# A change to a kernel

A Trainium2 kernel in raw Bass. Each change is traced through the code before it is run; then its result is given, and at the end why.

## The inputs

The reference program's inputs, by name, type and shape:

~~~text
x: float32 [32, 128, 128]
fside_Bx1x1024x16_0: float32 [32, 1, 128, 16]
cond_1024: float32 [32, 128]
L0_cond_W: float32 [128, 128]
L0_cond_fc_bias: float32 [128]
L0_attn_c: float32 [16, 64, 8]
L0_attn_Wq: float32 [128, 128]
L0_attn_bq: float32 [128]
L0_attn_Wk: float32 [128, 128]
L0_attn_bk: float32 [128]
L0_attn_Wv: float32 [128, 128]
L0_attn_bv: float32 [128]
L0_attn_Wo: float32 [128, 128]
L0_attn_bo: float32 [128]
L0_attn_rel_table: float32 [127, 16]
L0_cond2_W: float32 [128, 256]
L0_cond2_b: float32 [128]
L0_cond2_alpha: float32 [128]
L0_ffn_Wg: float32 [8, 128]
L0_ffn_ln_scale: float32 [8, 128]
L0_ffn_ln_bias: float32 [8, 128]
L0_ffn_W1: float32 [8, 128, 32]
L0_ffn_b1: float32 [8, 32]
L0_ffn_W2: float32 [8, 32, 128]
L0_ffn_b2: float32 [8, 128]
L1_cond_Wx: float32 [128, 512]
L1_cond_Wh: float32 [128, 512]
L1_cond_b: float32 [512]
L1_attn_omega: float32 [64, 64]
L1_attn_wq: float32 [1024, 128]
L1_attn_wk: float32 [1024, 128]
L1_attn_wv: float32 [1024, 128]
L1_attn_wo: float32 [128, 1024]
L1_attn_bo: float32 [128]
L1_cond2_Wx: float32 [128, 512]
L1_cond2_Wh: float32 [128, 512]
L1_cond2_b: float32 [512]
L1_ffn_Wr: float32 [128, 16]
L1_ffn_br: float32 [16]
L1_ffn_W1: float32 [16, 128, 128]
L1_ffn_b1: float32 [16, 128]
L1_ffn_g1: float32 [16, 128]
L1_ffn_be1: float32 [16, 128]
L1_ffn_W2: float32 [16, 128, 128]
L1_ffn_b2: float32 [16, 128]
L2_cond_Wx: float32 [128, 512]
L2_cond_Wh: float32 [128, 512]
L2_cond_b: float32 [512]
L2_attn_W_q: float32 [128, 128]
L2_attn_W_dkv: float32 [128, 32]
L2_attn_W_uk: float32 [32, 128]
L2_attn_W_uv: float32 [32, 128]
L2_attn_W_o: float32 [128, 128]
L2_attn_ln_gamma: float32 [32]
L2_attn_ln_beta: float32 [32]
L2_cond2_W_z: float32 [128, 128]
L2_cond2_U_z: float32 [128, 128]
L2_cond2_C_z: float32 [128, 128]
L2_cond2_b_z: float32 [128]
L2_cond2_W_r: float32 [128, 128]
L2_cond2_U_r: float32 [128, 128]
L2_cond2_C_r: float32 [128, 128]
L2_cond2_b_r: float32 [128]
L2_cond2_W: float32 [128, 128]
L2_cond2_U: float32 [128, 128]
L2_cond2_C: float32 [128, 128]
L2_cond2_b: float32 [128]
L2_ffn_ew: float32 [6, 3]
L2_ffn_act_w: float32 [6]
L2_ffn_We: float32 [20, 128, 128]
L2_ffn_be: float32 [20, 128]
L2_ffn_Wq: float32 [6, 128, 128]
L2_ffn_Wk: float32 [6, 128, 128]
L2_ffn_Wv: float32 [6, 128, 128]
L2_ffn_Wo: float32 [6, 128, 128]
L2_ffn_ln_g: float32 [128]
L2_ffn_ln_b: float32 [128]
L3_cond_weight: float32 [128, 128]
L3_attn_Wq: float32 [128, 128]
L3_attn_Wk: float32 [128, 128]
L3_attn_Wv: float32 [128, 128]
L3_attn_Wo: float32 [128, 128]
L3_cond2_router_W: float32 [256, 8]
L3_cond2_router_bias: float32 [8]
L3_cond2_w1: float32 [128, 256]
L3_cond2_w3: float32 [128, 256]
L3_cond2_w2: float32 [256, 128]
L3_cond2_W1e: float32 [8, 128, 128]
L3_cond2_W2e: float32 [8, 128, 128]
L3_ffn_Wp: float32 [128, 128]
L3_ffn_sim_matrix: float32 [8, 128]
L3_ffn_temperature: float32 []
L3_ffn_W1: float32 [8, 128, 512]
L3_ffn_b1: float32 [8, 512]
L3_ffn_W2: float32 [8, 512, 128]
L3_ffn_b2: float32 [8, 128]
~~~

## The kernel

This version passes the check below. Parts that the changes do not touch are left out, as marked.

~~~python
import math
from contextlib import ExitStack, contextmanager
import numpy as np
import concourse.bass as bass
from concourse import mybir
F32 = mybir.dt.float32
ALU = mybir.AluOpType
ACT = mybir.ActivationFunctionType
AX_X = mybir.AxisListType.X
P = 128
NB = 32
NTOK = NB * P
BANK = 512
CHUNK = 512
# ... lines 15 to 40 left out
class View:
    def __init__(self, tile, pack):
        self.tile, self.at, here = tile, {}, 0
        for name, n in PACKS[pack].items():
            self.at[name] = (here, n)
            here += n
    def __call__(self, name, lo=0, n=None, rows=P, first=0):
        here, width = self.at[name]
        n = width - lo if n is None else n
        return self.tile[first:first + rows, here + lo:here + lo + n]
class Core:
# ... lines 52 to 59 left out
        self.ps = ctx.enter_context(nc.psum_tensor("banks", [P, 8, BANK], F32))
# ... lines 61 to 63 left out
        self.const = View(self.ctile, "const")
    def gate(self, ne):
# ... lines 66 to 70 left out
    before = nc.snapshot_sems()
# ... lines 72 to 87 left out
def low_rank_stage(core, dram, rel):
    nc, w, ps = core.nc, core.pack(0), core.ps
    with stage_scope(nc) as ctx:
# ... lines 91 to 104 left out
            sp.dma_start(core.ctile[:, :], dram["const"]).then_inc(core.loaded["const"], 16)
# ... lines 106 to 140 left out
        def _(dve):
# ... lines 142 to 150 left out
            def split_bias(h):
                done = h * 4
                whole = w("relT").rearrange("p (h q) -> p h q", q=P)[:, tok(h, 1), :]
                parts = [rel[:, k, :].rearrange("p (h q) -> p h q", q=P)[:, tok(h, 1), :] for k in range(3)]
                first, second = left[:, 0, :].unsqueeze(1), left[:, 1, :].unsqueeze(1)
                past(dve, split, done)
                dve.tensor_copy(parts[0], whole).then_inc(split, 1)
                dve.wait_ge(split, done + 1)
                dve.tensor_tensor(first, whole, parts[0], ALU.subtract).then_inc(split, 1)
                dve.wait_ge(split, done + 2)
                dve.tensor_copy(parts[1], first).then_inc(split, 1)
                dve.wait_ge(split, done + 3)
                dve.tensor_tensor(second, first, parts[1], ALU.subtract).then_inc(split, 1)
                dve.wait_ge(split, done + 4)
                dve.tensor_copy(parts[2], second)
# ... lines 166 to 181 left out
def attention_stage(core, name, steps, unroll, heads, cfg, next_load=None):
    nc, ps, const = core.nc, core.ps, core.const
# ... lines 184 to 190 left out
    TOP, OUT, CT, KEYS, BACK = 1, 2, 3, 4, 5
# ... lines 192 to 194 left out
    with stage_scope(nc) as ctx:
# ... lines 196 to 202 left out
        left, nothing = sb("max_left", [P, 16]), sb("max_zero", [P, 16])
        parts, tm, ident16 = [ctx.enter_context(nc.sbuf_tensor(f"{name}_{n}", [P, P], B16))
                              for n in ("max_parts", "max_turned", "ident_half")]
        pick = ctx.enter_context(nc.sbuf_tensor(f"{name}_max_pick", [P, 4, P], B16))
# ... lines 207 to 222 left out
        def own_columns(p, lo, hi):
            if not two:
                wide_ = vt[:, p, :, :].rearrange("q (a h) c -> q a (h c)", a=2)
                cut = lambda a: wide_[:, a, :].rearrange("q (h c) -> q h c", c=32)[:, :, 9 * a + lo:9 * a + hi]
                return [cut(0), cut(1)]
            return [vt[:, p, :, lo:hi]]
        def by_tile(t, lo, hi):
            if not two:
                return t.rearrange("q (h c) -> q h c", c=32)[:, :, 0:18].rearrange(
                    "q h (g c) -> q h g c", c=9)[:, :, :, lo:hi]
            return t.rearrange("q (h c) -> q h c", c=32)[:, :, lo:hi].unsqueeze(2)
# ... lines 234 to 249 left out
        def _(pool):
            pool.memset(parts[:, :], 0.0).then_inc(s["top_set"], 1)
            pool.memset(nothing[:, :], 0.0).then_inc(s["top_set"], 1)
            pool.tensor_copy(ident16[:, :], const("ident")).then_inc(s["top_set"], 1)
            pool.tensor_copy(pick[:, :, :], const("top_pick").unsqueeze(2).broadcast_to([P, 4, P])).then_inc(
# ... lines 255 to 261 left out
            def split_max(st):
                n = st.n
                tops, rest, none = [tile[:, :].rearrange("p (g t) -> p g t", g=4) for tile in (mt, left, nothing)]
                part = [parts[:, :].rearrange("p (g c) -> p g c", g=4)[:, :, 4 * k:4 * k + 4] for k in range(3)]
# ... lines 266 to 269 left out
                pool.tensor_tensor(part[0], tops, none, ALU.add).then_inc(s["split"], 1)
                pool.wait_ge(s["split"], n * 3 + 1)
                pool.tensor_tensor(rest, tops, part[0], ALU.subtract).then_inc(s["split"], 1)
                pool.wait_ge(s["split"], n * 3 + 2)
                pool.tensor_tensor(part[1], rest, none, ALU.add).then_inc(s["split"], 1)
                pool.wait_ge(s["split"], n * 3 + 3)
                pool.tensor_tensor(part[2], rest, part[1], ALU.subtract).then_inc(s["parts_ready"], 1)
# ... lines 277 to 283 left out
        def _(pe):
# ... lines 285 to 341 left out
            def turn_max(st, newest):
# ... lines 343 to 346 left out
                pe.matmul(ps[:, TOP, TOP_AT:TOP_AT + P], parts[:, :], ident16[:, :], start=True, stop=True).then_inc(s["m_done"], 1)
            def shift(st):
                pe.wait_ge(s["m_ready"], st.n + 1)
                for t in range(4):
                    for g in range(4):
                        rows = slice(32 * g, 32 * g + 32)
                        last = pe.matmul(ps[:, KEYS + g, t * P:(t + 1) * P], pick[rows, t, :], tm[rows, :], start=False,
# ... lines 354 to 493 left out
        def _(dve):
# ... lines 495 to 504 left out
            def normalise(st):
# ... lines 506 to 514 left out
                if not two:
                    dve.tensor_tensor(o[:, :].rearrange("p (h g d) -> p h g d", g=2, d=dh), by_tile(turned, 0, dh),
                                      scale.broadcast_to([P, 8, 2, dh]), ALU.mult).then_inc(s["context_ready"], 1)
                else:
                    tiles = turned.rearrange("p (g b r c) -> p g b r c", g=4, b=2, r=2)[:, :, :, :, 0:dh]
                    over = rs[:, :].rearrange("p (g b r) -> p g b r", g=4, b=2).unsqueeze(4)
                    dve.tensor_tensor(o[:, :].rearrange("p (b g r d) -> p g b r d", b=2, g=4, r=2), tiles,
                                      over.broadcast_to([P, 4, 2, 2, dh]), ALU.mult).then_inc(s["context_ready"], 1)
# ... lines 523 to 536 left out
def plain_attention(core, k, rel=None):
    w, const, ps = core.pack(k), core.const, core.ps
    with_bias = rel is not None
    def cfg(nc, ctx, s, name, qt, km, ot):
        src = ctx.enter_context(nc.sbuf_tensor(f"{name}_src", [P, 2, P], F32))
        zero = None if with_bias else ctx.enter_context(nc.sbuf_tensor(f"{name}_zero", [P, 1], F32))
        if with_bias:
            summed = ctx.enter_context(nc.sbuf_tensor(f"{name}_biased", [P, 2, BANK], F32))
            ident16 = ctx.enter_context(nc.sbuf_tensor(f"{name}_ident16", [P, P], mybir.dt.bfloat16))
# ... lines 546 to 573 left out
        def dve_k(dve, st, bank, head_mask):
            n, m = st.n, st.m
            dve.wait_ge(s["qk_done"], n + 1)
            dve.scalar_tensor_tensor(out=km[:, m % 2, :, :], in0=ps[:, bank, P:2 * P].unsqueeze(1).broadcast_to([P, 4, P]),
                                     scalar=bk, in1=head_mask.unsqueeze(2).broadcast_to([P, 4, P]),
# ... lines 579 to 586 left out
        if with_bias:
            def bias_turned(pe, out, g):
                for part in range(3):
                    pe.matmul(out, ident16[:, :], rel[:, part, g * BANK:(g + 1) * BANK].rearrange(
                        "p (t j) -> p t j", t=4), start=(part == 0), stop=False, skip_group_check=True)
            def added(dve, bank, n, g, read):
                here = summed[:, g % 2, :].rearrange("p (t j) -> p t j", t=4)
                past(dve, s["max_ready"], n * 4 + (g - 1))
                dve.tensor_tensor(here, bank, w("rel", g * BANK, BANK).rearrange("p (t j) -> p t j", t=4),
                                  ALU.add).then_inc(read, 1)
                dve.wait_ge(read, n * 4 + (g + 1))
                return here
# ... lines 599 to 601 left out
AHEAD = 4
UNROLL_T = 8
def layer0_attention(core, dram):
    with ExitStack() as ctx:
        rel = ctx.enter_context(core.nc.sbuf_tensor("rel_parts", [P, 3, 16 * P], mybir.dt.bfloat16))
        low_rank_stage(core, dram, rel)
        attention_stage(core, "attn0", NB, 4, 16, plain_attention(core, 0, rel))
def positions(tile, t, n=1):
    return tile[:, :].rearrange("p (b t) -> p t b", t=P)[:, bass.ds(t, n), :]
# ... lines 611 to 618 left out
def in_group(bank, k, gates=1):
    return bank[:, 0:gates * AHEAD * NB].rearrange("p (g t b) -> p g t b", g=gates, t=AHEAD)[:, :, k % AHEAD, :]
FILL, FIRST_FILLS = 7, 28
def fill_clock(pe, core, n, bank=FILL):
# ... lines 623 to 627 left out
    def s(self, offset=0):
        return self.i * WAVE_PERIOD + (self.c + offset)
# ... lines 630 to 633 left out
WAVE_PERIOD, WAVE_LAG, WAVE_FIRST, WAVE_LAST = 16, 32, 44, P - AHEAD
# ... lines 635 to 642 left out
FIRST_LAG, FIRST_KNOWN = 16, 28
def leaky_experts_lstm_stage(core, next_load):
    nc, ps, const = core.nc, core.ps, core.const
    w, v = core.pack(1), core.pack(2)
    NE, NH = 8, 256
    ALL, TURN, OUT = 4, 5, 6
# ... lines 649 to 655 stand in the diff
        ring = sb("leaky_states", [P, WAVE_PERIOD, NB])
        leak, half_b = sb("leak_twice", [P, 1]), sb("half_bias", [P, 1])
        gl, gz, pre_act = (sb(n, [P, 1, NB]) for n in ("leaky_tanh", "gz", "pre_act"))
        rhs = sb("router_centre_hidden", [P, NE + P + NH])
# ... lines 660 to 662 left out
        lg, hot, g = sb("scores", [P, NE]), sb("hot", [P, NE]), sb("gate", [P, P])
        best, first = sb("best", [P, 1]), sb("first", [P, 1])
        sq = sb("square", [P, P + 1])
        var, half_var, inv, part = (sb(n, [P, 1]) for n in ("variance", "half_variance", "inverse", "part"))
# ... lines 667 to 670 left out
        th = sb("gates_tanh", [P, 4, NB])
        og, c2, fc, ic, tc = (sb(n, [P, NB]) for n in ("output_gate", "c_twice", "fc", "ic", "tc"))
        bias_w = sb("bias_parts", [96, P], B16)
        bias_left = sb("bias_left", [4, 2, P])
        bias_half = sb("bias_half", [4, P], B16)
        pick = sb("gate_pick", [96, 4, AHEAD, NB], B16)
        s = {n: sem(n) for n in [
            "leak_ready", "set", "folded", "shifts_done", "centred_done", "rows_done", "halved", "bias_split",
# ... lines 679 to 685 stand in the diff
                return None
            return st.every4(lag)
        def leaky_runs(st, known):
            return not known or st.c < P
        def lstm_runs(st, known):
            return not known or FIRST_LAG <= st.c < FIRST_LAG + P
        def run(eng, body):
            wave_loop(eng, body, FIRST_KNOWN, P - AHEAD, P + FIRST_LAG)
# ... lines 694 to 696 left out
        def leaky_state(st):
            return const("cond").unsqueeze(1) if st.c == 0 else ring[:, (st.c - 1) % WAVE_PERIOD, :].unsqueeze(1)
# ... lines 699 to 702 left out
        def _(pool):
            pool.memset(newton_const[:, 0:1], -0.5).then_inc(s["const_ready"], 1)
            pool.memset(newton_const[:, 1:2], 1.5).then_inc(s["const_ready"], 1)
            pool.wait_ge(s["const_ready"], 2)
            def newton(tile):
# ... lines 708 to 711 left out
                for r in range(3):
                    pool.tensor_tensor(part[:, :], inv[:, :], inv[:, :], ALU.mult).then_inc(s["newton"], 1)
                    pool.wait_ge(s["newton"], at + (4 * r + 2))
                    pool.tensor_tensor(part[:, :], part[:, :], half_var[:, :], ALU.mult).then_inc(s["newton"], 1)
                    pool.wait_ge(s["newton"], at + (4 * r + 3))
                    pool.tensor_tensor(part[:, :], part[:, :], newton_const[:, 1:2], ALU.add).then_inc(s["newton"], 1)
                    pool.wait_ge(s["newton"], at + (4 * r + 4))
                    last = pool.tensor_tensor(inv[:, :], inv[:, :], part[:, :], ALU.mult)
# ... lines 720 to 729 left out
        def _(pe):
            wait_pack(pe, core, 1)
            def leaky_pre(quad, base):
                lo = 2 + quad % 2
                pe.matmul(ps[:, lo, 0:AHEAD * NB].rearrange("p (t b) -> p t b", t=AHEAD), w("WzT"),
                          positions(core.x, base, AHEAD), start=True, stop=False, skip_group_check=True)
# ... lines 736 to 751 stand in the diff
                    pe.wait_ge(s["stored"], st.every4(FIRST_LAG - 4) + 1)
# ... lines 753 to 763 stand in the diff
                past(pe, s["unit_ready"], tile)
                past(pe, s["scores_ready"], tile)
                if st.c == HIDDEN:
                    pe.wait_ge(s["folded"], 15)
# ... lines 768 to 784 left out
            def fold(st):
                if st.c == 1:
                    for e in range(NE):
                        lo = 32 * (e % 4)
                        last = pe.matmul(ps[lo:lo + 32, TURN, e // 4:e // 4 + 1], w("W1", e * 32, 32),
# ... lines 790 to 792 left out
                    pe.matmul(ps[:, ALL, 0:NH], const("center"), scaled[:, :], start=True, stop=True).then_inc(
                        s["centred_done"], 1)
                if st.c == 3:
                    pe.wait_ge(s["folded"], 14)
                    pe.matmul(ps[:, ALL, 0:NH], ones[:, :], diag[:, :], start=True, stop=True).then_inc(
                        s["rows_done"], 1)
            def body(st, known):
                if lstm_runs(st, known):
                    lstm(st)
                if leaky_runs(st, known):
                    leaky(st)
                tile = tile_at(st, HIDDEN, known)
                if tile is not None:
                    hidden(st, tile)
                tile = tile_at(st, TURNED, known)
                if tile is not None:
                    turn(tile)
                tile = tile_at(st, OUTPUT, known)
                if tile is not None:
                    output(tile)
                if not known or 0 <= st.c // 4 * 4 + 4 - FIRST_LAG < P:
# ... lines 814 to 816 left out
                both = leaky_runs(st, known) and lstm_runs(st, known)
                fill_clock(pe, core, FILLS[st.c % 4] if both else 4)
                if known:
                    fold(st)
            pe.wait_ge(core.filled, 1)
            leaky_pre(0, 0)
            fill_clock(pe, core, FIRST_FILLS)
            run(pe, body)
        @block.scalar
        def _(act):
# ... lines 827 to 834 stand in the diff
                               scale=0.5).then_inc(s["leaky_gate_ready"], 1)
            def cell_tanh(st):
                act.wait_ge(s["c_ready"], st.s(1 - FIRST_LAG))
                act.activation(tc[:, :], c2[:, :], ACT.Tanh, scale=0.5).then_inc(s["tc_ready"], 1)
            def leaky_out(st):
                act.wait_ge(s["mixed"], st.s(1))
                act.activation(ring[:, st.c % WAVE_PERIOD, :].unsqueeze(1), pre_act[:, :, :], ACT.Tanh,
# ... lines 842 to 848 left out
                act.activation(lg[:, :], ps[:, ALL, 0:NE], ACT.Copy).then_inc(s["scores_ready"], 1)
            def gelu(tile):
                act.wait_ge(s["turn_done"], tile + 1)
                past(act, s["out_done"], tile)
                act.activation(ht[:, :], ps[:, TURN, 0:NH], ACT.Gelu).then_inc(s["gelu_ready"], 1)
                act.activation(gt[:, :], ps[:, TURN, NH:NH + P], ACT.Copy).then_inc(s["gt_ready"], 1)
            def body(st, known):
                if lstm_runs(st, known):
                    lstm_tanh(st)
                if leaky_runs(st, known):
                    leaky_tanh(st)
                if lstm_runs(st, known):
                    cell_tanh(st)
                if leaky_runs(st, known):
                    leaky_out(st)
                tile = tile_at(st, HIDDEN, known)
                if tile is not None:
                    square(tile)
                tile = tile_at(st, TURNED, known)
# ... lines 868 to 871 left out
        def _(dve):
# ... lines 873 to 880 left out
            dve.memset(pick[:, :, :, :], 0.0).then_inc(s["set"], 1)
# ... lines 882 to 898 left out
                        dve.tensor_scalar(diag[:, j * P:(j + 1) * P], const("ident"), b1[:, j:j + 1], None,
                                          ALU.mult).then_inc(s["folded"], 1)
                if st.c == 3:
                    dve.wait_ge(s["rows_done"], 1)
                    dve.tensor_copy(b1_rows[:, :], ps[:, ALL, 0:NH]).then_inc(s["folded"], 1)
# ... lines 904 to 912 stand in the diff
                    dve.tensor_scalar(v("Wx", 0, 3 * P), v("Wx", 0, 3 * P), 0.5, None, ALU.mult).then_inc(
                        s["halved"], 1)
                    dve.tensor_scalar(v("Wh", 0, 3 * P), v("Wh", 0, 3 * P), 0.5, None, ALU.mult).then_inc(
                        s["halved"], 1)
                if st.c == 11:
# ... lines 918 to 923 left out
                    link(dve.tensor_copy(bias_w[32:36, :], bias_half[:, :]))
                    dve.tensor_copy(bias_w[64:68, :], bias_left[:, 1, :]).then_inc(s["bias_ready"], 1)
            def cell(st):
                dve.wait_ge(s["th_ready"], st.s(1 - FIRST_LAG))
# ... lines 928 to 942 stand in the diff
                dve.wait_ge(s["leaky_gate_ready"], st.s(1))
                dve.scalar_tensor_tensor(out=gz[:, :, :], in0=gl[:, :, :], scalar=1.0, in1=positions(core.x, st.s()),
                                         op0=ALU.add, op1=ALU.mult).then_inc(s["gz_ready"], 1)
            def leaky_mix(st):
                dve.wait_ge(s["gz_ready"], st.s(1))
                past(dve, s["leaky_ready"], st.s())
                dve.scalar_tensor_tensor(out=pre_act[:, :, :], in0=leaky_state(st), scalar=leak[:, :],
# ... lines 950 to 972 left out
            def units(tile):
# ... lines 974 to 980 left out
                dve.tensor_tensor(um[:, :].rearrange("p (e h) -> p e h", e=NE),
                                  u[:, :].rearrange("p (e h) -> p e h", e=NE),
                                  g[:, 0:NE].unsqueeze(2).broadcast_to([P, NE, 32]), ALU.mult).then_inc(
                    s["masked_ready"], 1)
            def store(tile):
                dve.wait_ge(s["out_done"], tile + 1)
                xs = positions(core.x, tile * 4, AHEAD)
                dve.tensor_tensor(xs, ps[:, OUT, 0:P].rearrange("p (t b) -> p t b", t=AHEAD), xs, ALU.add).then_inc(
                    s["stored"], 1)
            def body(st, known):
                lstm = lstm_runs(st, known)
                if lstm:
                    cell(st)
                if leaky_runs(st, known):
                    leaky_gate(st)
                if lstm:
                    state(st)
                if leaky_runs(st, known):
                    leaky_mix(st)
                tile = tile_at(st, ROUTED, known)
                if tile is not None:
                    sums(tile)
                    route(tile)
# ... lines 1004 to 1013 left out
def lstm_experts_lstm_stage(core, dram):
    nc, ps, const = core.nc, core.ps, core.const
# ... lines 1016 to 1019 left out
    STATE, SIDE, HBANK, TURN, OUT = 2, 3, 4, 6, 7
    HSRC, GSRC, KEPT = 14, 20, WAVE_LAG + AHEAD + 3
    NEWTON, ROUTING = 11, 16
    FOLD, FOLD_BIAS = (3, 7, 4, 5), 3
    HALF = P // 2
    I32 = mybir.dt.int32
    B16 = mybir.dt.bfloat16
    gates = core.gate(NE)
    with stage_scope(nc) as ctx:
        sb = lambda n, shape, t=F32: ctx.enter_context(nc.sbuf_tensor(f"wave_{n}", shape, t))
        sem = lambda n: nc.alloc_semaphore("wave_" + n)
        th = sb("gates_tanh", [P, 4, HALF])
        c2, fc, ic = (sb(n, [P, HALF]) for n in ("c_twice", "fc", "ic"))
        tc, hb = (sb(n, [P, 2, HALF]) for n in ("tc", "state_by_batch"))
        ring = sb("states", [P, 2, WAVE_PERIOD, NB])
        xq = sb("inputs", [P, 2, 2, AHEAD * NB])
# ... lines 1036 to 1038 left out
        pick = sb("group_pick", [96, P], B16)
# ... lines 1040 to 1046 left out
        g = sb("gate", [P, 2, P])
# ... lines 1048 to 1051 left out
        half_var, inv, part = (sb(n, [P, 2, 4]) for n in ("half_variance", "inverse", "part"))
# ... lines 1053 to 1060 left out
        s = {n: sem(n) for n in [
            "halved", "bias_split", "bias_ready", "z_done", "th_ready", "parts", "c_ready", "tc_ready",
            "batch_ready", "turned_ready", "h_ready", "c_set", "fold_done", "folded", "split", "rows_done", "rows_ready",
            "source_ready", "x_later", "x_earlier", "kept", "g_ready",
            "logits_done", "lg_ready", "route", "dist_tanh", "gates_ready", "gt_done", "gt_ready",
            "h_done", "square_ready", "summed", "eps_ready", "const_ready", "guess_ready", "newton",
# ... lines 1067 to 1076 left out
        def group_at(st, part, known):
            if known and not ROUTE <= st.c - part < ROUTE + P:
                return None
            return st.group(ROUTE) if (st.c - ROUTE) % WAVE_PERIOD == part else None
# ... lines 1081 to 1093 left out
        def _(pool):
            pool.memset(newton_const[:, 0, :], -0.5).then_inc(s["const_ready"], 1)
            pool.memset(newton_const[:, 1, :], 1.5).then_inc(s["const_ready"], 1)
            pool.memset(unit[:, :], 1.0).then_inc(s["const_ready"], 1)
            pool.wait_ge(s["const_ready"], 3)
            unit_quad = unit[:, :].unsqueeze(2).broadcast_to([P, AHEAD, NB])
            def input_quad(j, time, parity):
                xs = positions(core.x, time, AHEAD)
                pool.tensor_tensor(xq[:, j, parity, :].rearrange("p (t b) -> p t b", t=AHEAD), xs,
                                   unit_quad, ALU.mult).then_inc(s["x_earlier" if j else "x_later"], 1)
            def inputs(st, known):
                past(pool, s["z_done"], st.s())
# ... lines 1106 to 1110 left out
            def keep(time, m):
                states = ring[:, 0, 4 * m:4 * m + 4, :]
                pool.tensor_tensor(positions(core.a, time, AHEAD), states, unit_quad, ALU.mult).then_inc(s["kept"], 1)
            def source(st, tile):
                m = (st.c - HSRC) // 4 % 4
                pool.wait_ge(s["h_ready"], tile * 4 + 4)
                states = ring[:, 1, 4 * m:4 * m + 4, :]
                pool.tensor_tensor(src[:, m, :].rearrange("p (t b) -> p t b", t=AHEAD), states,
                                   unit_quad, ALU.mult).then_inc(s["source_ready"], 1)
            def tile_gates(tile, m, group):
# ... lines 1121 to 1123 left out
                pool.tensor_copy(g[:, m, 0:NE].unsqueeze(1), gates[:, tok(tile, 1), :]).then_inc(s["g_ready"], 1)
            def newton(n, q):
                m, at = q % 2, n * NEWTON
                hv, y, z = half_var[:, m, :], inv[:, m, :], part[:, m, :]
# ... lines 1128 to 1149 left out
            def body(st, known):
# ... lines 1151 to 1159 left out
                if tile is not None:
                    pool.wait_ge(s["h_ready"], st.s(-3))
# ... lines 1162 to 1171 left out
            pool.wait_ge(s["h_ready"], P + WAVE_LAG)
            keep(P - AHEAD, 3)
        @block.tensor
        def _(pe):
            wait_pack(pe, core, 3)
            def bias(st, known):
                early = known and st.c + 1 < WAVE_LAG
                if known and st.c + 1 in (0, WAVE_LAG):
                    pe.wait_ge(s["halved"], 3 if early else 6)
                    pe.wait_ge(s["bias_ready"], 4 if early else 5)
                pe.matmul(ps[:, (st.c + 1) % 2, :], pick[0:68, :], bias_w[0:68, int(early), :].unsqueeze(
                    1).broadcast_to([68, 2, 4 * HALF]), start=True, stop=False, skip_group_check=True)
            def gates_part(st, j, half, state, name):
                lo, at = NB * (2 * half + j), st.c // 2 % 2 * 4 * HALF
                return pe.matmul(ps[lo:lo + NB, st.c % 2, at:at + 4 * HALF].rearrange(
                    "p (g f) -> p g f", g=4), state, half_of(packs[j], name, half), start=False,
                    stop=name == "Wh", skip_group_check=True)
            def inputs(st, known):
# ... lines 1190 to 1196 left out
                for half in range(2):
                    for j in js:
                        gates_part(st, j, half, xq[:, j, parity, k * NB:(k + 1) * NB], "Wx")
            def recurrent(st, known):
                past(pe, s["h_ready"], st.s())
# ... lines 1202 to 1206 left out
                last.then_inc(s["z_done"], 1)
# ... lines 1208 to 1319 left out
        def _(act):
# ... lines 1321 to 1335 left out
            def gate_tanh(st):
                at = st.c // 2 % 2 * 4 * HALF
                act.wait_ge(s["z_done"], st.s(1))
                act.activation(th[:, :, :], ps[:, st.c % 2, at:at + 4 * HALF].rearrange("p (g f) -> p g f", g=4),
                               ACT.Tanh).then_inc(s["th_ready"], 1)
            def cell_tanh(st):
                act.wait_ge(s["c_ready"], st.s(1))
                for half in range(2):
                    rows = slice(half * HALF, (half + 1) * HALF)
                    last = act.activation(tc[rows, half, :], c2[rows, :], ACT.Tanh, scale=0.5)
                last.then_inc(s["tc_ready"], 1)
            def state(st, known):
# ... lines 1348 to 1353 left out
                act.activation(ring[:, :, st.c % WAVE_PERIOD, :], ps[:, STATE, 0:2 * NB].rearrange(
                    "p (j b) -> p j b", j=2), ACT.Copy).then_inc(s["h_ready"], 1)
# ... lines 1356 to 1360 left out
            def distance(group):
                act.wait_ge(s["route"], group * ROUTING + 12)
                act.activation(dist[:, :], dist[:, :], ACT.Tanh, scale=0.5).then_inc(s["dist_tanh"], 1)
# ... lines 1364 to 1383 left out
        def _(dve):
            def prepare(j, k):
                wait_pack(dve, core, k)
                v, done = packs[j], 0 if j == 1 else 3
                dve.tensor_scalar(v("Wx", 0, 3 * P), v("Wx", 0, 3 * P), 0.5, None, ALU.mult).then_inc(s["halved"], 1)
# ... lines 1389 to 1408 left out
                dve.tensor_copy(bias_w[64:68, j, :], bias_left[:, 1, j, :]).then_inc(s["bias_ready"], 1)
            dve.memset(bias_w[:, :, :], 0.0).then_inc(s["c_set"], 1)
            dve.memset(pick[:, :], 0.0).then_inc(s["c_set"], 1)
# ... lines 1412 to 1419 left out
            for base in (0, 32, 64):
                dve.tensor_copy(pick[base:base + 4, :], const("gate_pick", rows=4)).then_inc(s["bias_ready"], 1)
# ... lines 1422 to 1449 left out
            def cell(st):
                dve.wait_ge(s["th_ready"], st.s(1))
                past(dve, s["c_ready"], st.s())
                dve.scalar_tensor_tensor(out=fc[:, :], in0=th[:, 1, :], scalar=1.0, in1=c2[:, :], op0=ALU.add,
                                         op1=ALU.mult).then_inc(s["parts"], 1)
                dve.scalar_tensor_tensor(out=ic[:, :], in0=th[:, 0, :], scalar=1.0, in1=th[:, 3, :], op0=ALU.add,
                                         op1=ALU.mult).then_inc(s["parts"], 1)
                dve.wait_ge(s["parts"], st.s(1) * 2)
                dve.scalar_tensor_tensor(out=c2[:, :], in0=fc[:, :], scalar=0.5, in1=ic[:, :], op0=ALU.mult,
                                         op1=ALU.add).then_inc(s["c_ready"], 1)
            def state(st):
                dve.wait_ge(s["tc_ready"], st.s(1))
                dve.scalar_tensor_tensor(out=hb[:, :, :], in0=th[:, 2:3, :].broadcast_to([P, 2, HALF]), scalar=1.0,
                                         in1=tc[:, :, :], op0=ALU.add, op1=ALU.mult).then_inc(s["batch_ready"], 1)
            def logits(tile):
                dve.wait_ge(s["logits_done"], tile + 1)
                dve.tensor_tensor(lg[:, tok(tile, 1), :], ps[:, SIDE, 0:NE].unsqueeze(1), w("br").unsqueeze(1),
                                  ALU.add).then_inc(s["lg_ready"], 1)
            over = lambda t: t[:, :].unsqueeze(2).broadcast_to([P, 4, NE])
            tie = const("tie16").unsqueeze(1).broadcast_to([P, 4, NE])
# ... lines 1470 to 1524 left out
            def units(n, q):
                dve.wait_ge(s["inv_ready"], n + 1)
                past(dve, s["turn_done"], n - 1)
                dve.tensor_tensor(u[:, q % 2, :].rearrange("p (e j) -> p e j", e=4),
                                  ps[:, HBANK + q % 2, :].rearrange("p (e j) -> p e j", e=4),
                                  inv[:, q % 2, :].unsqueeze(2).broadcast_to([P, 4, P]), ALU.mult).then_inc(
                    s["unit_ready"], 1)
            def add(st, n, tile, q):
# ... lines 1533 to 1538 left out
                for j in range(4):
                    e = 4 * q + j
                    y, gate = ps[:, OUT, j * P:(j + 1) * P], g[:, m, e:e + 1]
                    if q == 0:
                        last = dve.tensor_scalar(acc[:, m, j, :], y, gate, None, ALU.mult)
                    else:
                        last = dve.scalar_tensor_tensor(out=acc[:, m, j, :], in0=y, scalar=gate, in1=acc[:, m, j, :],
                                                        op0=ALU.mult, op1=ALU.add)
                last.then_inc(s["y_added"], 1)
            def store(tile):
                dve.wait_ge(s["total_done"], tile + 1)
                xs = positions(core.x, tile * 4, AHEAD)
                dve.tensor_tensor(xs, ps[:, SIDE, 0:P].rearrange("p (t b) -> p t b", t=AHEAD), xs, ALU.add).then_inc(
# ... lines 1552 to 1582 left out
def gru_stage(core, next_load=None):
    nc, w, ps, const = core.nc, core.pack(5), core.ps, core.const
    with stage_scope(nc) as ctx:
# ... lines 1586 to 1590 left out
        (r_done, z_done, cand_done, r_ready, z_ready, rh_ready, cand_ready, zh_ready, rest_ready, zc_ready, h_ready,
         zeroed, cond_done, shift_ready) = map(sem, [
             "r_done", "z_done", "cand_done", "r_ready", "z_ready", "rh_ready", "cand_ready", "zh_ready", "rest_ready",
             "zc_ready", "h_ready", "zeroed", "cond_done", "shift_ready"])
        block = ctx.enter_context(nc.Block())
        R, Z, CAND, COND = 0, 2, 4, 6
        def state(t):
            return start_state[:, :, :] if isinstance(t, int) and t == 0 else positions(core.a, t - 1)
# ... lines 1599 to 1603 left out
        def _(pe):
            wait_pack(pe, core, 5)
            for which, c_w in enumerate(("Cr", "Cz", "C")):
# ... lines 1607 to 1610 left out
            def pre(base, parity, which):
                bank, x_w = ((R, "Wr"), (Z, "Wz"), (CAND, "W"))[which]
                out = ps[:, bank + parity, 0:AHEAD * NB].rearrange("p (t b) -> p t b", t=AHEAD)
                pe.matmul(out, const("ident"), shift[:, which:which + 1, :].broadcast_to([P, AHEAD, NB]), start=True,
# ... lines 1615 to 1617 left out
            def recurrent(k):
                parity, lo = k // AHEAD % 2, k % AHEAD * NB
# ... lines 1620 to 1628 left out
            def step(t, k):
# ... lines 1630 to 1632 left out
                rec(Z, "Uz", zc[:, :, :], True).then_inc(z_done, 1)
# ... lines 1634 to 1649 left out
        def _(act):
            def step(t, k):
# ... lines 1652 to 1654 left out
                act.wait_ge(z_done, t + 1)
                act.activation(z[:, :, :], in_group(ps[:, Z + bank, :], k), ACT.Sigmoid).then_inc(z_ready, 1)
                act.wait_ge(cand_done, t + 1)
                act.activation(cand[:, :, :], in_group(ps[:, CAND + bank, :], k), ACT.Tanh).then_inc(cand_ready, 1)
            time_loop(act, step)
        @block.vector
        def _(dve):
# ... lines 1662 to 1670 left out
            def step(t, k):
# ... lines 1672 to 1682 left out
                dve.tensor_tensor(positions(core.a, t), zc[:, :, :], rest[:, :, :], ALU.add).then_inc(h_ready, 1)
            time_loop(dve, step)
def cells_norm_stage(core):
    nc, w, ps, const = core.nc, core.pack(5), core.ps, core.const
    EACH, TURNED = CHUNK // P, 4
    with stage_scope(nc) as ctx:
# ... lines 1689 to 1729 left out
        def _(pool):
            wait_pack(pool, core, 5)
            for c in range(NCHUNK):
                here = core.x[:, tok(c * CHUNK, CHUNK)]
                pool.tensor_tensor(here, here, w("ln_b").broadcast_to([P, CHUNK]), ALU.add).then_inc(s["beta_added"], 1)
        @block.vector
        def _(dve):
# ... lines 1737 to 1740 left out
            def scale(c):
                dve.wait_ge(s["inv_ready"], c + 1)
                past(dve, s["turned_done"], c - 1)
                dve.tensor_tensor(o[:, c % 2, :, :], ps[:, c % 4, :].rearrange("p (j d) -> p j d", j=EACH),
                                  inv[:, c, :].unsqueeze(2).broadcast_to([P, EACH, P]), ALU.mult).then_inc(
                    s["scaled"], 1)
            def write(c):
                here = core.x[:, tok(c * CHUNK, CHUNK)]
# ... lines 1749 to 1772 left out
def router_stage(core, name, k, src, ne, router, gate_fn, gates, extra=None, act_fn=None, pe_first=None, next_load=None):
    nc, ps = core.nc, core.ps
# ... lines 1775 to 1811 left out
def expert_stage(core, name, k, ne, gates, hidden, out_rhs, depth, rows_of, b2=None, shared=None, finish=None,
                 next_load=None, setup=None, n_hidden=None):
    nc, ps, const = core.nc, core.ps, core.const
    nj = n_hidden
    slots = 2 * max(depth, 1) if depth > 1 else 3
    with stage_scope(nc) as ctx:
# ... lines 1818 to 1821 left out
        g = sb("gate", [P, 4, ne])
        gt = sb("gate_turned", [ne, 4, P])
        s = {n: sem(n) for n in ["g_ready", "gt_done", "gt_ready", "init_done", "h_done", "h_ready", "y_done",
# ... lines 1825 to 1845 left out
        def _(pe):
# ... lines 1847 to 1852 left out
            def one(c):
# ... lines 1854 to 1870 left out
                for e in range(ne):
                    tile, lo, n = rows_of(e)
# ... lines 1873 to 1877 left out
                    pe.wait_ge(s["h_ready"], c * nj + (tile + depth))
# ... lines 1879 to 1891 left out
        def _(act):
            wait_pack(act, core, k)
            users = [max([e for e in range(ne) if first_tile(e) <= j < first_tile(e) + depth]) for j in range(nj)]
            def one(c):
# ... lines 1896 to 1902 left out
                for j in range(nj):
# ... lines 1904 to 1909 left out
                    hidden["act"](act, c, j, j % 2, hs[:, j % slots, :], bufs).then_inc(s["h_ready"], 1)
# ... lines 1911 to 1938 left out
def layer3_gates(core):
    w = core.pack(7)
    def extra(sb, sem):
# ... lines 1942 to 1944 left out
        def pool(pool):
            pool.tensor_copy(core.b[:, :].rearrange("p (b t) -> p b t", t=P),
                             core.const("cond").unsqueeze(2).broadcast_to([P, NB, P])).then_inc(b["cond_ready"], 1)
# ... lines 1948 to 1973 left out
def layer3_experts(core):
    w, ps = core.pack(7), core.ps
# ... lines 1976 to 1989 left out
    def act_first(act, c, b):
        for f in range(2):
            act.wait_ge(b["gate_done"], c * 2 + (f + 1))
            past(act, b["up_ready"], c * 2 + (f - 1))
            act.activation(b["gate"][:, f, :], ps[:, 6, :], ACT.Silu).then_inc(b["gate_ready"], 1)
    def dve_first(dve, c, b):
        for f in range(2):
            dve.wait_ge(b["up_done"], c * 2 + (f + 1))
            dve.wait_ge(b["gate_ready"], c * 2 + (f + 1))
            past(dve, b["s"]["init_done"], c)
            dve.tensor_tensor(b["up"][:, f, :], ps[:, 7, :], b["gate"][:, f, :], ALU.mult).then_inc(b["up_ready"], 1)
# ... lines 2001 to 2016 left out
    w, ps, const = core.pack(7), core.ps, core.const
# ... lines 2018 to 2086 left out
def wide_expert_stage(core, out):
    nc, w, ps, const = core.nc, core.pack(7), core.ps, core.const
    NE, DEPTH = 8, 4
    PER = NE * DEPTH
    OUT, SUM, GTURN = 2, 4, 5
    gates = core.gate(NE)
    with stage_scope(nc) as ctx:
# ... lines 2094 to 2097 left out
        g = sb("gate", [P, 2, 4, NE])
        gt = sb("gate_turned", [P, 2, CHUNK])
        s = {n: sem(n) for n in ["set", "g_ready", "gt_done", "gt_ready", "h_done", "h_ready", "y_done", "y_added",
# ... lines 2101 to 2124 left out
        def _(pe):
# ... lines 2126 to 2131 left out
            def output(c, e):
                past(pe, s["y_added"], c * NE + (e - 1))
                pe.wait_ge(s["h_ready"], c * PER + (e + 1) * DEPTH)
# ... lines 2135 to 2171 left out
        def _(act):
            wait_pack(act, core, 7)
            act.wait_ge(s["set"], 1)
            def one(c, p, first, last):
                for e in range(NE):
                    past(act, s["y_done"], c * NE + (e - 1))
                    for f in range(DEPTH):
                        j = e * DEPTH + f
                        act.wait_ge(s["h_done"], c * PER + (j + 1))
                        act.activation(hs[:, e % 2 * DEPTH + f, :], ps[:, f % 2, :], ACT.Gelu,
                                       bias=w("b1", j, 1)).then_inc(s["h_ready"], 1)
# ... lines 2183 to 2188 left out
        def _(dve):
            def add(c, p, e):
                dve.wait_ge(s["y_done"], c * NE + (e + 1))
                past(dve, s["y_added"], c * NE + e)
                for t in range(4):
                    y, gate = ps[:, OUT + e % 2, t * P:(t + 1) * P], g[:, p, t, e:e + 1]
# ... lines 2195 to 2214 left out
def linear_attention_stage(core, next_load=None):
    nc, w, ps, const = core.nc, core.pack(2), core.ps, core.const
    NJ, DH = 8, 64
    NP = NJ // 2
    QK, VAL, PHI, SCORE, SUMS, OUT = 0, 1, 2, 4, 6, 7
# ... lines 2220 to 2222 left out
    with stage_scope(nc) as ctx:
# ... lines 2224 to 2376 left out
        def _(dve):
# ... lines 2378 to 2395 left out
            def normalise(st):
# ... lines 2397 to 2406 left out
                dve.tensor_tensor(o[:, st.m % 2, :, :].rearrange("p a (h d) -> p (a h) d", h=2), total[:, :, 0:DH],
                                  inv[:, :].unsqueeze(2).broadcast_to([P, HEADS, DH]), ALU.mult).then_inc(
# ... lines 2409 to 2426 left out
def latent_stage(core):
    nc, w, ps, const = core.nc, core.pack(4), core.ps, core.const
    LAT, HALF, WEIGHT = 32, NB // 2, 7
    with stage_scope(nc) as ctx:
# ... lines 2431 to 2479 left out
        def _(dve):
            wait_pack(dve, core, 4)
            for h in range(2):
# ... lines 2483 to 2487 left out
                dve.tensor_tensor(o[:, h, :, :], ps[:, h, :].rearrange("p (j c) -> p j c", j=HALF),
                                  inv[:, h, :].unsqueeze(2).broadcast_to([P, HALF, LAT]), ALU.mult).then_inc(
# ... lines 2490 to 2495 left out
def latent_attention(core):
    w, const, ps = core.pack(4), core.const, core.ps
    def cfg(nc, ctx, s, name, qt, km, ot):
# ... lines 2499 to 2502 left out
        ident16, mask16 = [ctx.enter_context(nc.sbuf_tensor(f"{name}_{n}", [P, P], mybir.dt.bfloat16))
# ... lines 2504 to 2534 left out
        def dve_k(dve, st, bank, head_mask):
# ... lines 2536 to 2547 left out
            dve.tensor_tensor(km[:, p, :, :], key[:, :].unsqueeze(1).broadcast_to([P, 4, P]),
                              head_mask.unsqueeze(2).broadcast_to([P, 4, P]), ALU.mult).then_inc(s["k_ready"], 1)
# ... lines 2550 to 2557 left out
    nc, w, ps = core.nc, core.pack(5), core.ps
# ... lines 2559 to 2588 left out
    w, const, ps = core.pack(5), core.const, core.ps
# ... lines 2590 to 2646 left out
def layer2_cells(core, next_load=None):
# ... lines 2648 to 2656 left out
    nc, w, ps, const = core.nc, core.pack(6), core.ps, core.const
# ... lines 2658 to 2728 left out
        core = Core(nc, ctx)
# ... lines 2730 to 2746 left out
def host_layout(i):
    f = np.float32
    part = np.arange(P)
# ... lines 2750 to 2778 left out
        rows = np.zeros((4, 4 * 64), f)
# ... lines 2780 to 2832 left out
    for name, parts in dict(const=c, p0=p0, p1=p1, p2=p2, p3=p3, p4=p4, p5=p5, p6=p6, p7=p7).items():
# ... lines 2834 to 2851 left out
~~~

## The check

Each version is built for the chip and then run in the instruction-level simulator with its race detector on. The run must end, and the outputs must be finite and agree with the reference within bounds. A version can fail by a data race, a semaphore race, a deadlock, NaN or inf, wrong values, a read of memory that it has not written, or a refusal by the build. The simulator fills memory that was never written with NaN and refuses most reads of bytes that still belong to an earlier tile.

## Change 1, to the kernel above

~~~diff
--- before.py
+++ after.py
@@ -649,7 +649,8 @@
     HIDDEN, ROUTED, UNITS, TURNED, OUTPUT = 4, 5, 7, 9, 10
     NEWTON = 12
     I32, B16 = mybir.dt.int32, mybir.dt.bfloat16
-    FILLS = (2, 3, 2, 3)
+    FILLS = (0, 1, 1, 1)
+    GATES = (0, 1, 3, 2)
     with stage_scope(nc) as ctx:
         sb = lambda n, shape, t=F32: ctx.enter_context(nc.sbuf_tensor(f"first_{n}", shape, t))
         sem = lambda n: nc.alloc_semaphore("first_" + n)
@@ -679,7 +680,7 @@
             "bias_ready", "leaky_z_done", "leaky_gate_ready", "gz_ready", "mixed", "leaky_ready", "hidden_done",
             "scores_ready", "square_ready", "summed", "shift_ready", "guess_ready", "newton", "inv_ready", "route",
             "hot_ready", "unit_ready", "masked_ready", "turn_done", "gelu_ready", "gt_ready", "out_done", "stored",
-            "z_done", "th_ready", "parts", "c_ready", "gate_ready", "tc_ready", "h_ready", "const_ready"]}
+            "z_done", "o_done", "th_ready", "to_ready", "parts", "c_ready", "gate_ready", "tc_ready", "h_ready", "const_ready"]}
         block = ctx.enter_context(nc.Block())
         def tile_at(st, lag, known):
             if (st.c - lag) % 4 or known and not 0 <= (st.c - lag) // 4 < NB:
@@ -736,16 +737,19 @@
             def leaky(st):
                 past(pe, s["leaky_ready"], st.s())
                 lo = st.c % 4 * NB
-                pe.matmul(ps[:, 2 + st.c // 4 % 2, lo:lo + NB].unsqueeze(1), w("WhT"), leaky_state(st), start=False,
+                out = ps[:, 2 + st.c // 4 % 2, :].rearrange("p (j t) -> p j t", j=4)
+                pe.matmul(out[:, :, lo:lo + NB], w("WhT"), leaky_state(st).broadcast_to([P, 4, NB]), start=False,
                           stop=True, skip_group_check=True).then_inc(s["leaky_z_done"], 1)
             def lstm(st):
                 past(pe, s["h_ready"], st.s(-FIRST_LAG))
                 state = const("cond").unsqueeze(1) if st.c == FIRST_LAG else positions(core.a, st.s(-FIRST_LAG - 1))
-                for z in range(4):
-                    lo = (z * AHEAD + st.c % 4) * NB
+                for at, z in enumerate(GATES):
+                    lo = (at * AHEAD + st.c % 4) * NB
                     last = pe.matmul(ps[:, st.c // 4 % 2, lo:lo + NB].unsqueeze(1), v("Wh", z * P, P), state,
                                      start=False, stop=True, skip_group_check=True)
-                last.then_inc(s["z_done"], 1)
+                    if at == 2:
+                        last.then_inc(s["z_done"], 1)
+                last.then_inc(s["o_done"], 1)
             def lstm_pre(st):
                 k, bank = st.c % 4, (st.c // 4 + 1) % 2
                 if k == 0:
@@ -753,11 +757,11 @@
                     if st.c == FIRST_LAG - 4:
                         wait_pack(pe, core, 2)
                         pe.wait_ge(s["halved"], 3)
-                        pe.wait_ge(s["bias_ready"], 4)
+                        pe.wait_ge(s["bias_ready"], 10)
                     pe.matmul(ps[:, bank, :], bias_w[0:68, :], pick[0:68, :, :, :], start=True, stop=False,
                               skip_group_check=True)
                 out = ps[:, bank, k * AHEAD * NB:(k + 1) * AHEAD * NB].rearrange("p (t b) -> p t b", t=AHEAD)
-                pe.matmul(out, v("Wx", k * P, P), positions(core.x, st.s(4 - k - FIRST_LAG), AHEAD), start=False,
+                pe.matmul(out, v("Wx", GATES[k] * P, P), positions(core.x, st.s(4 - k - FIRST_LAG), AHEAD), start=False,
                           stop=False, skip_group_check=True)
             def hidden(st, tile):
                 pe.wait_ge(s["leaky_ready"], st.s())
@@ -827,8 +831,10 @@
             act.wait_ge(s["leak_ready"], 2)
             def lstm_tanh(st):
                 act.wait_ge(s["z_done"], st.s(1 - FIRST_LAG))
-                act.activation(th[:, :, :], ps[:, st.c // 4 % 2, :].rearrange(
-                    "p (g t b) -> p g t b", g=4, t=AHEAD)[:, :, st.c % 4, :], ACT.Tanh).then_inc(s["th_ready"], 1)
+                here = ps[:, st.c // 4 % 2, :].rearrange("p (g t b) -> p g t b", g=4, t=AHEAD)[:, :, st.c % 4, :]
+                act.activation(th[:, 0:3, :], here[:, 0:3, :], ACT.Tanh).then_inc(s["th_ready"], 1)
+                act.wait_ge(s["o_done"], st.s(1 - FIRST_LAG))
+                act.activation(th[:, 3:4, :], here[:, 3:4, :], ACT.Tanh).then_inc(s["to_ready"], 1)
             def leaky_tanh(st):
                 act.wait_ge(s["leaky_z_done"], st.s(1))
                 act.activation(gl[:, :, :], in_group(ps[:, 2 + st.c // 4 % 2, :], st.c), ACT.Tanh, bias=half_b[:, :],
@@ -904,9 +910,10 @@
             def prepare(st):
                 if st.c == 6:
                     for base in (0, 32, 64):
-                        dve.tensor_copy(pick[base:base + 4, :, :, :], const("gate_pick", rows=4).rearrange(
-                            "p (g b) -> p g b", g=4).unsqueeze(2).broadcast_to([4, 4, AHEAD, NB])).then_inc(
-                            s["bias_ready"], 1)
+                        gate = const("gate_pick", rows=4).rearrange("p (g b) -> p g b", g=4).unsqueeze(2)
+                        for lo, hi, z in ((0, 2, 0), (2, 3, 3), (3, 4, 2)):
+                            dve.tensor_copy(pick[base:base + 4, lo:hi, :, :], gate[:, z:z + hi - lo].broadcast_to(
+                                [4, hi - lo, AHEAD, NB])).then_inc(s["bias_ready"], 1)
                 if st.c == 10:
                     wait_pack(dve, core, 2)
                     dve.tensor_scalar(v("b", rows=3), v("b", rows=3), 0.5, None, ALU.mult).then_inc(s["halved"], 1)
@@ -928,15 +935,16 @@
                 past(dve, s["c_ready"], st.s(-FIRST_LAG))
                 dve.scalar_tensor_tensor(out=fc[:, :], in0=th[:, 1, :], scalar=1.0, in1=c2[:, :], op0=ALU.add,
                                          op1=ALU.mult).then_inc(s["parts"], 1)
-                dve.scalar_tensor_tensor(out=ic[:, :], in0=th[:, 0, :], scalar=1.0, in1=th[:, 3, :], op0=ALU.add,
+                dve.scalar_tensor_tensor(out=ic[:, :], in0=th[:, 0, :], scalar=1.0, in1=th[:, 2, :], op0=ALU.add,
                                          op1=ALU.mult).then_inc(s["parts"], 1)
                 dve.wait_ge(s["parts"], st.s(1 - FIRST_LAG) * 2)
                 dve.scalar_tensor_tensor(out=c2[:, :], in0=fc[:, :], scalar=0.5, in1=ic[:, :], op0=ALU.mult,
                                          op1=ALU.add).then_inc(s["c_ready"], 1)
-                dve.tensor_scalar(og[:, :], th[:, 2, :], 0.5, 0.5, ALU.mult, ALU.add).then_inc(s["gate_ready"], 1)
+                dve.wait_ge(s["to_ready"], st.s(1 - FIRST_LAG))
+                dve.tensor_scalar(og[:, :], th[:, 3, :], 0.5, 0.5, ALU.mult, ALU.add).then_inc(s["gate_ready"], 1)
             def state(st):
+                dve.wait_ge(s["tc_ready"], st.s(1 - FIRST_LAG))
                 dve.wait_ge(s["gate_ready"], st.s(1 - FIRST_LAG))
-                dve.wait_ge(s["tc_ready"], st.s(1 - FIRST_LAG))
                 dve.tensor_tensor(positions(core.a, st.s(-FIRST_LAG)), tc[:, :].unsqueeze(1), og[:, :].unsqueeze(1),
                                   ALU.mult).then_inc(s["h_ready"], 1)
             def leaky_gate(st):
~~~

### Trace

1. The hunks, in order.
- FILLS goes from (2,3,2,3) to (0,1,1,1), and GATES = (0,1,3,2) is new.
- Semaphores `o_done` and `to_ready` are added.
- `leaky`: the output becomes four groups of 32 columns in bank 2 or 3, and the state is broadcast four times.
- `lstm`: slot `at` holds gate GATES[at] in bank 0 or 1. `z_done` moves to the third matmul, and `o_done` is on the fourth.
- `lstm_pre`: `bias_ready` is awaited at 10 instead of 4, and Wx is taken by GATES[k].
- `lstm_tanh`: one activation becomes two, on th[:, 0:3] and th[:, 3:4].
- `prepare`: each group of pick rows is filled by three copies.
- `cell`: ic reads th slot 2, og reads slot 3, and a `to_ready` wait is added.
- `state`: two waits swap places.

2. FILLS. `fill_clock(pe, core, FILLS[st.c % 4] if both else 4)` is now called with 0 when c%4 is 0. Its body is left out, so an effect of n=0 cannot be read. Nothing printed waits on a fill.

3. Leaky matmul. With j=4, each group is 128 columns. At c=0, lo=0, the columns are 0–31, 128–159, 256–287 and 384–415 of bank 2. At c=3, lo=96. At c=127, c//4%2=1 gives bank 3, lo=96, ending at column 511. The total is 128 fp32 columns, within one bank. Do the extra columns accumulate on stale data? `leaky_pre` uses start=True, and the Trainium skill's PSUM page says that clears the written-bits of the whole 2 KiB bank over the written quadrants. The extra groups are therefore overwritten, each once per quad. ACT reads through `in_group` with gates=1, columns 0–127 only, so the extra groups never reach a value. Group j=0 keeps the old address.

4. Bank use of that matmul: can it write while ACT reads the same bank? It sits behind `past(pe, s["leaky_ready"], st.s())`, and the previous step's ring state comes after its gate tanh. That orders the previous read before this write. Banks 2 and 3 are apart from 0/1, ALL=4, TURN=5, OUT=6 and FILL=7.

5. Gate permutation. Slots 0–3 hold gates 0, 1, 3, 2. Wx for k=2 uses GATES[2]=3 and for k=3 uses 2; Wh matches. The pick copies (0,2,0), (2,3,3), (3,4,2) put gates 0 and 1 in slots 0–1, gate 3 in slot 2, gate 2 in slot 3. The halving acts on weights of gates 0–2 by original index, untouched. `ic` takes slot 2, which is gate 3 as before; `og` takes slot 3, which is gate 2 as before. The values agree.

6. Pick shapes and count. const gate_pick is viewed as [4, 4, 1, 32]; slice z:z+2 broadcasts to [4,2,4,32], and z:z+1 to [4,1,4,32], matching each destination. Start partitions are 0, 32 and 64, as before. Nine copies plus the one printed increment after bias_w gives 10, against the former 3+1=4. The wait at 10 therefore needs all of them, on one DVE semaphore.

7. Waits and possible cycles, first trip c=16. PE runs four Wh matmuls: `z_done`=1 on the third, `o_done`=1 on the fourth. ACT waits z_done 1, then o_done 1, then the leaky gate, then c_ready. DVE waits th_ready 1, issues fc, ic and c2, waits to_ready 1, issues og. ACT's to_ready increment precedes its own c_ready wait, and PE issues the fourth matmul without any wait after the third. No loop forms. At c=143 all counts are 128, similarly. Swapping the waits in `state` leaves both required.

8. Reuse of th. The next step's th[:, 0:3] is written after the next z_done, which follows `past(pe, s["h_ready"], ...)`. h_ready follows `gate_ready`, `tc_ready` and therefore c_ready, which itself follows the `parts` wait. All readers of both th parts are done. The new write to slot 3 lies behind the same chain.

9. The early read of bank 0/1. The writer is:
`if at == 2: last.then_inc(s["z_done"], 1)`, followed by the at=3 matmul into `ps[:, st.c // 4 % 2, lo:lo + NB]`.
The reader is `act.wait_ge(s["z_done"], ...)` and then `act.activation(th[:, 0:3, :], here[:, 0:3, :], ACT.Tanh)`, with `here` in the same bank st.c//4%2.
Does anything order the fourth matmul against that read? At c=16, bank 0: the matmul writes columns 384–415; the activation reads 0–31, 128–159, 256–287. The bytes are disjoint. Both touch all 128 partitions of bank 0. The o_done wait stands after the first activation, so it orders only the second one. PE issues the fourth matmul straight after the third, with no wait on th_ready. The pair is unordered.

10. Meaning of the overlap. The Trainium skill's PSUM page says a TensorE write and a ScalarE read in one bank and quadrant at the same time raise PSUM_COLLISION even at disjoint columns, and that software must guard by bank and quadrant rather than by address. The previous version had z_done on the last matmul, so ACT's read followed all four writes. Now the guard is missing on every one of the 128 LSTM steps: c=20 has it in bank 1, c=143 again in bank 1 (143//4=35), at slot columns 480–511.

11. Could timing hide it? The fourth matmul is 32 columns wide and may be finished before ACT starts after its semaphore. That would be a matter of latency, not of order; a bank check based on ordering flags it, one based on cycles might not.

12. Remaining place: `lstm_pre` writes bank (c//4+1)%2, the opposite bank to the one ACT reads at step c. At c=20 it starts bank 0 anew after `past(pe, s["h_ready"], ...)` in `lstm`, which covers the previous step's tanh reads. This holds.

13. Weighing. Permutation, counts, shapes and wait cycles are consistent. The one fault found is the unordered PE write and ACT read in one PSUM bank, present in every LSTM step. The forecast is a data race by bank conflict, with some chance that disjoint columns escape the detector.

Verdict before the run: it fails with a data race (chance of passing: 24 in 100).

### Result

The version failed with a data race.

~~~text
PsumBankConflict: PSUM bank conflict (core 0): Activation READ(banks) and the earlier PE WRITE(banks) both use PSUM bank 0, partitions 0-31, and nothing orders them: the earlier instruction is PE instruction #2515 and engine Activation is only synchronized with PE instructions through #2514.
Prior Instruction I-2664 :  PE Matmult out=[dt.float32@banks_set+384:[[4096, 128], [1, 32]]] in=[dt.float32@constants_set+1322:[[1702, 128], [1, 32]], dt.float32@weights0_set+768:[[5377, 128], [1, 128]]] start_tensor_calc=False stop_tensor_calc=True tile_size=(128, 128) tile_position=(0, 0)  update:S[first_o_done]++1
Current Instruction I-3558 : ACT Activation wait:S[first_z_done]>=1 out=[dt.float32@first_gates_tanh_set:[[128, 128], [1, 96]]] in=[dt.float32@banks_set:[[4096, 128], [128, 3], [1, 32]], 0, 1, 0] func=ActivationFunctionType.Tanh  update:S[first_th_ready]++1
~~~

## Trying a fix

Step 9 found this: PE #2515, which increments `first_o_done`, writes bank 0 from column 384, while the Activation after `z_done` >= 1 is synchronized only through #2514. No bank is free for the output gate, so the fourth matmul must wait for `th_ready`, preserving the early tanh.

~~~diff
--- before.py
+++ after.py
@@ -745,4 +745,6 @@
                 state = const("cond").unsqueeze(1) if st.c == FIRST_LAG else positions(core.a, st.s(-FIRST_LAG - 1))
                 for at, z in enumerate(GATES):
+                    if at == 3:
+                        pe.wait_ge(s["th_ready"], st.s(1 - FIRST_LAG))
                     lo = (at * AHEAD + st.c % 4) * NB
                     last = pe.matmul(ps[:, st.c // 4 % 2, lo:lo + NB].unsqueeze(1), v("Wh", z * P, P), state,
~~~

The first tanh now finishes reading its bank before the fourth matmul writes there; `o_done` still orders the second tanh after that write. At c=16 the awaited count is 1, and at c=143 it is 128. The new risk is a cycle: `th_ready` needs only the three matmuls already issued and ACT's work of earlier steps, whose printed needs from PE lie in those steps. Left-out waits, or a second fault hidden so far, are the remaining doubt. Chance of passing: 85 in 100.

The patched version passed the check.

The run confirms that the `th_ready` wait closes the conflict and ends without a deadlock; it was not run on a chip. The patch cures the fault, keeping both activations and every line of the change. It gives up overlap: the fourth matmul, and in PE's queue `leaky(st)` behind it, now wait for the first tanh. The cause's "must wait" holds only if that early read stays; awaiting `o_done` before it would order the pair too.

## Why change 1 failed

The deciding rule, from the Trainium skill's page on PSUM, is that TensorE and ScalarE accesses need an order per bank and quadrant, not per address. Before the change `z_done` sat on the last matmul, so all four writes preceded ACT's read. A chip would be harmed where the accesses overlap: that page reports PSUM_COLLISION and wrong read data. Whether these two meet in time was not run.

The trace in hindsight. Steps 9 and 10 decided it: "The pair is unordered", and the bank-and-quadrant rule.

Step 2's "called with 0 when c%4 is 0" is too broad: it holds only where `both` is true, from c=16 to c=127, and elsewhere the argument stays 4.

The failure settles the doubt of step 11: the simulator judged by order, not by timing. Step 2 rested on the left-out body of `fill_clock`, and step 6 on there being no further increment of `bias_ready` in left-out lines. The patched version keeps both hunks and passed, so neither brought a fault that the check finds.

To carry over. When a semaphore increment is moved to an earlier matmul so that another engine starts sooner, check whether the later matmuls write a PSUM bank and quadrant that this engine accesses, even at disjoint columns, and whether anything else orders the two.
